# A change to a kernel

A Trainium2 kernel in raw Bass. Each change is traced through the code before it is run; then its result is given, and at the end why.

## The inputs

From the reference program:

~~~python
kernel_name = 'mk_metaformer_d1_conv_nhwc256_r4_6ef7ac'
~~~

The reference program's inputs, by name, type and shape:

~~~text
x: float32 [4, 48, 48, 64]
L0_conv_W_qkv: float32 [64, 192]
L0_conv_b_qkv: float32 [192]
L0_conv_W_proj: float32 [64, 64]
L0_conv_b_proj: float32 [64]
L0_ffn_router_w: float32 [8, 64]
L0_ffn_w1: float32 [8, 682, 64]
L0_ffn_w2: float32 [8, 64, 682]
L0_ffn_w3: float32 [8, 682, 64]
~~~

## The kernel

This version passes the check below. Parts that the changes do not touch are left out, as marked.

~~~python
from contextlib import ExitStack
import numpy as np
import concourse.bass as bass
from concourse import mybir
F32 = mybir.dt.float32
BF16 = mybir.dt.bfloat16
U32 = mybir.dt.uint32
U16 = mybir.dt.uint16
I32 = mybir.dt.int32
ALU = mybir.AluOpType
ACT = mybir.ActivationFunctionType
AX = mybir.AxisListType.X
P = 128
BATCH, SIDE, C = 4, 48, 64
HEADS, HD = 8, 8
WIN, DIL, SHIFT = 8, 2, 4
N = WIN * WIN
TOKENS = BATCH * SIDE * SIDE
TILES = TOKENS // P
PER_IMAGE = SIDE * SIDE // N
G = 4
GROUPS = TILES // G
QKV = 3 * C
E, H = 8, 682
FULL = H // P
REST = H - FULL * P
CHUNKS = FULL + 1
assert CHUNKS == 6
WCOLS = CHUNKS * P
RING = 4
HELD = 3
SLOTS = 384
SUB = SLOTS // P
EARLY = (1, 1, 1, 0, 0, 0)
OWN = 3
BEHIND = OWN + 2
SKIP = [EARLY.count(e) * SLOTS for e in range(E)]
REGION = TOKENS + SLOTS + max(SKIP)
MAX_TILES = 2 * TOKENS // SLOTS + E + len(EARLY)
assert EARLY[-1] == 0 and len(EARLY) == OWN + 3
ROW = C + 2
EPS_C, EPS_T = 1e-6, 1e-5
BIG = -1.0e30
THIRD, THIRD_SHIFT = 171, 9
assert SUB == 3 and all(x * THIRD >> THIRD_SHIFT == x // SUB for x in range(TOKENS // P + SUB + 1))
MASKED_PER_IMAGE = PER_IMAGE // 3
MASK_TILE = BATCH * (PER_IMAGE - MASKED_PER_IMAGE) // 2
LAG_SCORE, LAG_MAX, LAG_PT, LAG_PV, LAG_PV2, LAG_PROJ = 4, 4, 5, 5, 6, 8
GT = G * P
FILL_GROUPS = 5
DRAIN_GROUPS = 4
LAST_SENT = 4
FIRST_LAST = GROUPS - LAST_SENT
LAST_UNMASKED = FILL_GROUPS + E - 1
assert (LAST_UNMASKED + 1) * G == MASK_TILE + LAG_SCORE
FIRST_TILES = 5 * G
K_IDENT, K_ROPE, K_SUM, K_HEAD, K_VMASK, K_IOTA, K_BASE, K_SKIP, K_TIL = 0, 128, 256, 384, 388, 390, 398, 406, 414
K_COLS = 422
W_QK, W_V, W_BIAS, W_VBIAS = 0, 128, 192, 194
W_COLS = 195
B_IDENT, B_TRI, B_ONES, B_MASK = 0, 128, 256, 384
B_COLS = 448
def build(nc, x_win, x_res, w_qkv, w_proj, router, w13, w2, kf, kb, tok_id, pad_rows, out):
    ctx = ExitStack()
    with ctx:
        def sb(name, shape, dt=F32):
            return ctx.enter_context(nc.sbuf_tensor(name, shape, dt))
        def sem(name):
            return ctx.enter_context(nc.semaphore(name))
        rows_dram = nc.dram_tensor("expert_rows", (E * REGION, ROW), U32, kind="Internal").ap()
        x_all = sb("x_all", [P, TILES, C])
        res_all = sb("res_all", [P, TILES, C])
        wqkv_sb = sb("wqkv_sb", [P, W_COLS])
        wproj_sb = sb("wproj_sb", [C + 1, C])
        router_sb = sb("router_sb", [P, 2 * E])
        w2_sb = sb("w2_sb", [P, E, CHUNKS, C])
        consts = sb("consts", [P, K_COLS])
        constb = sb("constb", [P, B_COLS], BF16)
        tok_sb = sb("tok_sb", [P, TILES])
        pad_sb = sb("pad_sb", [P, SUB, ROW], U32)
        ident = consts[:, K_IDENT:K_IDENT + P]
# ... lines 82 to 101 left out
        xn = sb("xn", [P, G, 2, C])
        xt = sb("xt", [P, GT])
        q_st = sb("q_st", [P, GT])
        k_st = sb("k_st", [P, GT])
# ... lines 106 to 116 left out
        ln2_sq = sb("ln2_sq", [P, G, C])
        ln2_var = sb("ln2_var", [P, G])
        ln2_vare = sb("ln2_vare", [P, G])
        ln2_rstd = sb("ln2_rstd", [P, G])
        xn2 = sb("xn2", [P, G, C])
        xn2_t = sb("xn2_t", [P, 2, P])
        rows = sb("rows", [P, 2 + LAST_SENT, G, 2, ROW], U32)
        logits = sb("logits", [P, G, E])
        top = sb("top", [P, G, E])
        top_i = sb("top_i", [P, G, E], U32)
        top_if = sb("top_if", [P, G, 2])
        top_d = sb("top_d", [P, G, E])
        top_e = sb("top_e", [P, G, E])
        zsum = sb("zsum", [P, G])
        two = sb("two", [P, G])
        gden = sb("gden", [P, G])
        grec = sb("grec", [P, G])
        gates = sb("gates", [P, G, 2])
        chosen = sb("chosen", [P, G, 2, E])
        members = sb("members", [P, G, E], BF16)
        counted = sb("counted", [P, E], BF16)
        group_sum = sb("group_sum", [P, E])
        place = sb("place", [P, G, E])
        place2 = sb("place2", [P, G, 2, E])
        slot_f = sb("slot_f", [P, G, 2])
        slot_u = sb("slot_u", [P, 2 + LAST_SENT, G, 2], U32)
        filled = sb("filled", [P, E])
        unused = sb("unused", [P, E])
        late_base = sb("late_base", [P, E])
        cnt_f = sb("cnt_f", [P, E])
        cnt_i = sb("cnt_i", [P, E], I32)
        til_i = sb("til_i", [P, E], I32)
        til_s = sb("til_s", [P, E], I32)
        til_f = sb("til_f", [P, E])
        til_m = sb("til_m", [P, E])
        ends_f = sb("ends_f", [P, E])
        zero8 = sb("zero8", [P, E])
        minus_half = sb("minus_half", [P, G])
        ends_i = sb("ends_i", [P, E], I32)
        ends_mf = sb("ends_mf", [P, E])
        ends_m = sb("ends_m", [P, E], I32)
        padrow_f = sb("padrow_f", [P, E])
        padrow_i = sb("padrow_i", [P, E], I32)
        w13_sb = sb("w13_sb", [P, E, CHUNKS, P])
        xin = sb("xin", [P, SUB, C + ROW], U32)
        meta = sb("meta", [P, MAX_TILES + 1, SUB, 2], U32)
        token = sb("token", [P, SUB], U32)
        xs = sb("xs", [P, SLOTS])
        gate_h = sb("gate_h", [P, RING, SLOTS])
        hid = sb("hid", [P, CHUNKS, SLOTS])
        y_t = sb("y_t", [C, SLOTS])
        spare = sb("spare", [P, E])
        y_odd = sb("y_odd", [C, SLOTS])
        y_out = sb("y_out", [P, SUB, C])
        y_mid = sb("y_mid", [P, SUB - 1, C])
        y_early = sb("y_early", [P, OWN, SUB, C])
        banks = ctx.enter_context(nc.psum_tensor("bank", [P, 8, 512], F32))
        ps = [banks[:, i, :] for i in range(8)]
        ps_proj = ps[0][:, 0:G * C]
        ps_log = ps[1][:, 0:G * E]
        ps_xn2t = ps[6][:, 0:2 * P]
        ps_pos = ps[6][:, 2 * P:2 * P + G * E]
        ps_bias = ps[3][C:C + 1, 0:C]
        ps_pt = ps[4]
        ps_pv = ps[5][:, 0:G * 72]
        ps_q = ps_v = ps[6]
        ps_xt = ps_k = ps_sum = ps[7]
        ps_ot = ps[7][0:C, :]
        ps_filled = ps[6][:, 2 * P + G * E:2 * P + (G + 1) * E]
        ps_cnt = ps[6][:, 2 * P + (G + 1) * E:2 * P + (G + 2) * E]
        ps_h = [ps[2 * r][:, 0:SLOTS] for r in range(RING)]
        ps_g = [ps[2 * r + 1][:, 0:SLOTS] for r in range(RING)]
        rest = banks[:, 2 * (FULL % RING):2 * (FULL % RING) + 2, 0:SLOTS // 2]
        ps_x = ps_h[2]
        ps_y = ps_h[3]
        ps_yt = [ps_g[2][:, c * C:(c + 1) * C] for c in range(SUB)]
        ps_yt_all = ps_g[2][:, 0:SUB * C].rearrange("p (a c) -> p a c", c=C)
        ps_yt_mid = ps_g[2][:, C:SUB * C].rearrange("p (a c) -> p a c", c=C)
        c_in, cb_in = sem("float_consts_in"), sem("other_consts_in")
        x_in, res_in, rest_in = sem("first_x_in"), sem("first_residual_in"), sem("rest_in")
        s_half = sem("minus_half_set")
        s_dummy = sem("dummy_rows_stored")
        w_in, wr_in, we_in = sem("w_qkv_in"), sem("w_proj_and_router_in"), sem("expert_weights_in")
        init_s = sem("init_done")
        s_bias, s_biased = sem("v_bias_projected"), sem("proj_bias_done")
        s1sum, s1mean, s1c, s1sq, s1var, s1vare, s1rstd, s1xn = [sem("ln1_" + n) for n in ("sum", "mean", "c", "sq", "var", "vare", "rstd", "xn")]
        s_xt, s_xtc = sem("xt_ps"), sem("xt_sb")
        s_qk, s_qst, s_kst = sem("q_and_k_ps"), sem("q_rope_done"), sem("k_rope_done")
        s_sum, s_kbd = sem("k_sum_ps"), sem("k_bd_done")
        s_v, s_vbd = sem("v_ps"), sem("v_bd_done")
        s_score, s_max, s_sub, s_exp = sem("score_ps"), sem("max_done"), sem("sub_done"), sem("exp_done")
        s_pt, s_ptc = sem("pt_ps"), sem("pt_sb")
        s_pv, s_rden, s_att = sem("pv_ps"), sem("rden_done"), sem("att_done")
        s_ot, s_otc = sem("ot_ps"), sem("ot_sb")
        s_proj, s_t = sem("proj_ps"), sem("t_done")
        s_tout = sem("t_stored")
        s2sum, s2mean, s2c, s2sq, s2var, s2vare, s2rstd, s2xn = [sem("ln2_" + n) for n in ("sum", "mean", "c", "sq", "var", "vare", "rstd", "xn")]
        s_x2t, s_x2tc, s_log, s_logc = sem("xn2t_ps"), sem("xn2t_sb"), sem("logits_ps"), sem("logits_sb")
        s_max8, s_idx, s_idxf, s_topd, s_tope = sem("max8"), sem("idx8"), sem("idx_f"), sem("top_d"), sem("top_e")
        s_z, s_gden, s_grec, s_gates = sem("z_two"), sem("gate_den"), sem("gate_rec"), sem("gates_done")
        s_chosen, s_members, s_gsum, s_counted, s_tstep = sem("chosen_done"), sem("members_done"), sem("group_sum"), sem("counted_done"), sem("tile_count_step")
        s_pos, s_place, s_place2, s_slotf, s_slotu = sem("pos_ps"), sem("place"), sem("place2"), sem("slot_f"), sem("slot_u")
        s_rows, s_meta = sem("rows_done"), sem("rows_meta")
        s_scat = [sem("rows_scattered_" + n) for n in ("even", "odd")]
        s_pad = sem("pads_stored")
        s_cnt, s_tile = sem("count_ps"), sem("tile_counts")
        s_xin, s_x2, s_xs = sem("xin_in"), sem("x_ps"), sem("xs_sb")
        s_h, s_silu, s_hid = sem("h_and_g_ps"), sem("silu_done"), sem("hid_done")
        s_yc, s_yodd, s_ytsb, s_yt = sem("y_ps"), sem("y_odd_half_sb"), sem("y_sum_sb"), sem("yt_ps")
        s_yout = [sem(f"y_out_{c}") for c in range(SUB)]
        s_added = [sem(f"y_added_{c}") for c in range(SUB)]
        s_kept, s_mid = sem("meta_kept"), sem("y_mid_done")
        s_prepad, s_base = sem("early_rows_padded"), sem("late_base_step")
        s_yearly = sem("y_early_done")
        s_eadded = [sem(f"y_early_added_{c}") for c in range(SUB)]
        out_v = out[0:TOKENS, :].rearrange("(t p) c -> p t c", p=P)
        block = ctx.enter_context(nc.Block())
        def groups(eng, body, by_pairs=True):
            def ok(t):
                return not isinstance(t, int) or 0 <= t < TILES
            for g in range(FILL_GROUPS):
                body(g * G, ok, False, g % 2)
            for lo, hi, masked in ((FILL_GROUPS, LAST_UNMASKED + 1, False), (LAST_UNMASKED + 1, GROUPS - 1, True)):
                assert (hi - lo) % 2 == 0
                if by_pairs:
# ... lines 242 to 247 left out
            for g in range(GROUPS - 1, GROUPS + DRAIN_GROUPS):
                body(g * G, ok, True, g % 2)
        def tiles_of(tg):
            if isinstance(tg, int):
                return bass.ds(tg, G)
            return bass.ds(nc.s_assert_within(tg, 0, TILES - G, skip_runtime_bounds_check_because="the loops step through whole groups"), G)
        def after(eng, s, t, back, scale=1):
            v = (t - back + 1) * scale if scale != 1 else t - back + 1
            if not isinstance(v, int):
                eng.wait_ge(s, v)
            elif v > 0:
                eng.wait_ge(s, min(v, TILES * scale))
        def landed(eng, tg, k):
            v = (tg - k * G) * 16 + 2 * G * 16
            if not isinstance(v, int) or v > 0:
                eng.wait_ge(s_scat[k], v)
        def buffer(tg, par):
            g = tg // G if isinstance(tg, int) else -1
            return 2 + g - FIRST_LAST if g >= FIRST_LAST else par
        def hold(eng):
            eng.nop(nofuse=True)
        @block.sync
        def _(sp):
            sp.dma_start(x_all[:, 0:FIRST_TILES, :], x_win[:, 0:FIRST_TILES, :]).then_inc(x_in, 16)
            sp.dma_start(consts[:], kf).then_inc(c_in, 16)
            sp.dma_start(wqkv_sb[:], w_qkv).then_inc(w_in, 16)
            for dst, src in ((constb[:].bitcast(U16), kb), (tok_sb[:], tok_id), (pad_sb[:], pad_rows)):
                sp.dma_start(dst, src).then_inc(cb_in, 16)
# ... lines 276 to 288 left out
            def body(b, ok, masked, par):
                tg = b - 2 * G
                if ok(tg):
                    after(sp, s_t, tg, -(G - 1))
                    sp.dma_start(out_v[:, tiles_of(tg), :], res_all[:, tiles_of(tg), :]).then_inc(s_tout, 16)
            groups(sp, body)
            def pad_end(e):
                at = sp.value_load(padrow_i[0:1, e:e + 1], min_val=e * REGION, max_val=e * REGION + TOKENS + SKIP[e])
                sp.dma_start(rows_dram[bass.ds(at, SLOTS), :].rearrange("(c p) r -> p c r", p=P),
                             pad_sb[:]).then_inc(s_pad, 16)
# ... lines 299 to 314 left out
            for k in range(2):
                sp.wait_ge(s_scat[k], 16 * TILES)
            start = len(EARLY)
            for e in range(E):
# ... lines 319 to 340 left out
        def _(pe):
# ... lines 342 to 344 left out
            def scores(tg, pair_no, masked):
                after(pe, s_qst, tg, -(G - 1))
                after(pe, s_kbd, tg, -(G - 1))
                after(pe, s_sub, tg + 2 * pair_no + 1, G)
                if pair_no == 0:
                    after(pe, s_t, tg - 2 * G, -(G - 1))
                    after(pe, s_logc, tg - 3 * G, -(G - 1))
                hold(pe)
                if masked:
                    for x in range(2):
                        pe.matmul(ps[2 * pair_no + x], ident_b, mask_b.unsqueeze(1).to_broadcast([P, HEADS, N]), start=True, stop=False)
                for k in range(2):
                    for x in range(2):
                        heads = slice(x * C, (x + 1) * C)
                        for w in range(2):
                            toks = slice((2 * pair_no + k) * P + w * N, (2 * pair_no + k) * P + (w + 1) * N)
                            mm = pe.matmul(ps[2 * pair_no + x][w * N:(w + 1) * N, k * 2 * P:(k + 1) * 2 * P],
                                           q_st[heads, toks], k_bd[heads, :, toks], start=not masked, stop=not masked or k == 1)
                mm.then_inc(s_score, 2)
            def turn_probs(t, jt):
                after(pe, s_ptc, t, 1)
                after(pe, s_exp, t, 0)
                hold(pe)
                for pr in range(4):
                    mm = pe.transpose(ps_pt[:, pr * P:(pr + 1) * P], probs[:, jt % 2, 2 * pr:2 * pr + 2, :], ident)
                mm.then_inc(s_pt, 1)
            def weigh_values(t, jt):
                after(pe, s_ptc, t, 0)
                after(pe, s_vbd, t - jt, -(G - 1))
                if jt == 0:
                    after(pe, s_att, t - G, -(G - 1))
                hold(pe)
                for pr in range(4):
                    for w in range(2):
                        mm = pe.matmul(ps_pv[w * N:(w + 1) * N, jt * 72 + pr * 18:jt * 72 + (pr + 1) * 18],
                                       pt[:, jt % 2, pr, w * N:(w + 1) * N],
                                       v_bd[:, jt, w, pr, :], start=True, stop=True)
                mm.then_inc(s_pv, 1)
            def turn_rows(n):
                pe.wait_ge(s_xin, (n + 1) * 32)
                hold(pe)
                for c in range(SUB):
                    mm = pe.transpose(ps_x[:, c * P:(c + 1) * P],
                                      xin[:, c, 0:2 * C].bitcast(F32), ident)
                mm.then_inc(s_x2, 1)
            def hidden(n, e, c):
                q = n * CHUNKS + c
                first = isinstance(n, int) and n == 0
                if c == 0:
                    pe.wait_ge(s_xs, n + 1)
                if first and c == 0:
                    pe.wait_ge(s_sub, TILES)
                    pe.wait_ge(s_t, TILES)
                    pe.wait_ge(s_logc, TILES)
                if first and c == 2:
                    pe.wait_ge(s_att, TILES)
                if first and c == 3:
                    pe.wait_ge(s_place, TILES)
                    pe.wait_ge(s_tstep, 1)
                if c < 2 and not first:
                    pe.wait_ge(s_hid, q + HELD - 1)
                if c == 2 and isinstance(n, int) and n < OWN + 2:
                    if n >= 2:
                        pe.wait_ge(s_yearly, n - 1)
# ... lines 409 to 415 left out
                if c < FULL:
                    pe.matmul(ps_h[c % RING], w13_sb[0:C, e, c, :], xs[0:C, :], start=True, stop=True)
                    pe.matmul(ps_g[c % RING], w13_sb[C:2 * C, e, c, :], xs[C:2 * C, :], start=True, stop=True).then_inc(s_h, 1)
                else:
                    half = SLOTS // 2
                    pe.matmul(ps_h[c % RING][:, 0:half], w13_sb[0:C, e, c, :], xs[0:C, 0:half], start=True, stop=True)
                    pe.matmul(ps_g[c % RING][:, 0:half], w13_sb[C:2 * C, e, c, :], xs[C:2 * C, half:], start=True, stop=True).then_inc(s_h, 1)
            def down(n, e, pair_no):
                pe.wait_ge(s_hid, n * CHUNKS + (HELD + max(2 * pair_no + 2, RING)))
                hold(pe)
                for half in range(2):
                    c = 2 * pair_no + half
                    mm = pe.matmul(ps_y[half * C:(half + 1) * C, :], w2_sb[:, e, c, :], hid[:, c, :],
                                   start=(c < 2), stop=(c >= CHUNKS - 2))
                mm.then_inc(s_yc, 1)
            def turn_y(k, hid_free):
                pe.wait_ge(s_ytsb, k)
                pe.wait_ge(s_hid, hid_free)
                hold(pe)
                for c in range(SUB):
                    mm = pe.transpose(ps_yt[c], y_t[:, c * P:(c + 1) * P], ident[0:C, 0:C])
                mm.then_inc(s_yt, 1)
            def body(b, ok, masked, par):
                att_g, out_g, route, send = b - G, b - 2 * G, b - 3 * G, b - 4 * G
                if isinstance(b, int) and b == TILES + 3 * G:
                    pe.wait_ge(we_in, 32)
                    pe.wait_ge(s_ptc, TILES)
                    turn_rows(0)
                    for c in range(2):
                        hidden(0, EARLY[0], c)
                if isinstance(b, int) and b == G:
                    pe.wait_ge(wr_in, 32)
                    pe.matmul(ps_bias, wqkv_sb[0:C, W_VBIAS:W_VBIAS + 1], wproj_sb[0:C, :], start=True, stop=True).then_inc(s_bias, 1)
                if isinstance(b, int) and b == LAG_PROJ:
                    pe.wait_ge(cb_in, 48)
                if ok(att_g):
                    scores(att_g, 0, masked)
                if ok(b - LAG_PV2):
                    weigh_values(b - LAG_PV2, 2)
                if ok(b - LAG_PT):
                    turn_probs(b - LAG_PT, 3)
                if ok(b):
                    after(pe, s1xn, b, -(G - 1))
                    after(pe, s_kbd, b - G, -(G - 1))
                    hold(pe)
                    for g in range(G):
                        mm = pe.transpose(ps_xt[:, g * P:(g + 1) * P], xn[:, g, :, :], ident)
                    mm.then_inc(s_xt, G)
                if ok(b - LAG_PV):
                    weigh_values(b - LAG_PV, 3)
                if ok(att_g):
                    if isinstance(b, int) and b == G:
                        pe.wait_ge(s_biased, 1)
                    scores(att_g, 1, masked)
                    turn_probs(att_g, 0)
                if ok(send):
                    after(pe, s_members, send, -(G - 1))
                    pe.wait_ge(s_counted, send + G)
                    after(pe, s_vbd, att_g, -(G - 1))
                    hold(pe)
                    if isinstance(b, int) and b == TILES:
                        pe.matmul(ps_filled, ones_b, counted[:], start=True, stop=True)
                    pe.matmul(ps_pos, tri_b, members[:], start=True, stop=False)
                    for g in range(1, G):
                        pe.matmul(ps_pos[:, g * E:G * E], ones_b, members[:, 0:G - g, :], start=False, stop=False)
                    pe.matmul(ps_pos, ones_b, counted[:].unsqueeze(1).to_broadcast([P, G, E]), start=False, stop=True).then_inc(s_pos, G)
                if ok(out_g):
                    after(pe, s_att, out_g, -(G - 1))
                    after(pe, s_xtc, b, -(G - 1))
                    after(pe, s_kbd, b - G, -(G - 1))
                    hold(pe)
                    for g in range(G):
                        mm = pe.transpose(ps_ot[:, g * P:(g + 1) * P], att[:, g, :], ident)
                    mm.then_inc(s_ot, G)
                if ok(att_g):
                    weigh_values(att_g, 0)
                if ok(route):
                    after(pe, s2xn, route, -(G - 1))
                    after(pe, s_vbd, att_g, -(G - 1))
                    after(pe, s_place, send, -(G - 1))
                    hold(pe)
                    for m in range(2):
                        mm = pe.transpose(ps_xn2t[:, m * P:(m + 1) * P], xn2[:, 2 * m:2 * m + 2, :], ident)
                    mm.then_inc(s_x2t, G)
                if ok(att_g):
                    turn_probs(att_g + 1, 1)
                if ok(b):
                    after(pe, s_xtc, b, -(G - 1))
                    after(pe, s_otc, out_g, -(G - 1))
                    after(pe, s_vbd, b - G, -(G - 1))
                    after(pe, s_x2tc, route, -(G - 1))
                    after(pe, s_place, send, -(G - 1))
                    hold(pe)
                    pe.matmul(ps_q, wqkv_sb[0:C, W_QK:W_QK + P], xt[0:C, :], start=True, stop=True)
                    pe.matmul(ps_k, wqkv_sb[C:2 * C, W_QK:W_QK + P], xt[C:2 * C, :], start=True, stop=True).then_inc(s_qk, G)
                if ok(out_g):
                    after(pe, s_otc, out_g, -(G - 1))
                    after(pe, s_sub, att_g + 1, 0)
                    hold(pe)
                    for g in range(G):
                        mm = pe.matmul(ps_proj[:, g * C:(g + 1) * C], att_t[:, g * P:(g + 1) * P], wproj_sb[:], start=True, stop=True)
                    mm.then_inc(s_proj, G)
                if ok(route):
                    after(pe, s_x2tc, route, -(G - 1))
                    after(pe, s_sub, att_g + 1, 0)
                    hold(pe)
                    for m in range(2):
                        mm = pe.matmul(ps_log[:, m * 2 * E:(m + 1) * 2 * E], xn2_t[:, m, :], router_sb[:], start=True, stop=True)
                    mm.then_inc(s_log, G)
                if ok(b):
                    after(pe, s_kst, b, -(G - 1))
                    hold(pe)
                    pe.matmul(ps_sum, sum_twins, k_st[:], start=True, stop=True).then_inc(s_sum, G)
                if ok(att_g):
                    weigh_values(att_g + 1, 1)
                if ok(att_g):
                    turn_probs(att_g + 2, 2)
                if ok(b):
                    after(pe, s_qst, b, -(G - 1))
                    hold(pe)
                    for w in range(2 * G):
                        for half in range(2):
                            own = slice(half * C, (half + 1) * C)
                            mm = pe.matmul(ps_v[own, w * C:(w + 1) * C], xt[own, w * N:(w + 1) * N], wqkv_sb[own, W_V:W_V + C], start=True, stop=True)
                    mm.then_inc(s_v, G)
            groups(pe, body, by_pairs=False)
            pe.wait_ge(s_counted, TILES + G)
            after(pe, s_place, TILES - 1, 0)
            pe.matmul(ps_cnt, ones_b, counted[:], start=True, stop=True).then_inc(s_cnt, 1)
            def tile(n, e):
                for c in range(2 if isinstance(n, int) and n == 0 else 0, CHUNKS):
                    hidden(n, e, c)
                if isinstance(n, int) and n == 0:
                    pe.wait_ge(s_hid, HELD + 3)
                else:
                    turn_y(n, n * CHUNKS + (HELD + 3))
                turn_rows(n + 1)
                for pair_no in range(CHUNKS // 2):
                    down(n, e, pair_no)
            for n, e in enumerate(EARLY):
                tile(n, e)
            pe.wait_ge(s_tile, 2)
            start = len(EARLY)
            for e in range(E):
                end = pe.value_load(ends_i[0:1, e:e + 1], min_val=len(EARLY) + e + 1, max_val=MAX_TILES)
                with pe.Fori(start, end) as n:
                    tile(n, e)
                start = end
            turn_y(start, start * CHUNKS + HELD)
        @block.scalar
        def _(act):
            act.wait_ge(c_in, 16)
            act.wait_ge(init_s, 2)
            def normalize1(tg):
                after(act, s1rstd, tg, -(G - 1))
                after(act, s1c, tg, -(G - 1))
                after(act, s_xt, tg, 1)
                for g in range(G):
                    mm = act.activation(xn[:, g, :, :], ln1_c[:, g, :].unsqueeze(1).to_broadcast([P, 2, C]), ACT.Copy, scale=ln1_rstd[:, g:g + 1])
                mm.then_inc(s1xn, G)
            def normalize2(tg):
                after(act, s2rstd, tg, -(G - 1))
                after(act, s2c, tg, -(G - 1))
                after(act, s_x2t, tg, 1)
                after(act, s_rows, tg, 1)
                for g in range(G):
                    mm = act.activation(xn2[:, g, :], ln2_c[:, g, :], ACT.Copy, scale=ln2_rstd[:, g:g + 1])
                mm.then_inc(s2xn, G)
            def keep_turned(t, jt):
                after(act, s_pt, t, 0)
                after(act, s_pv, t, 2)
                act.activation(pt[:, jt % 2, :, :], ps_pt[:, :], ACT.Copy).then_inc(s_ptc, 1)
            def exponent(t, jt):
                after(act, s_sub, t, 0)
                act.activation(probs[:, jt % 2, :, :], probs[:, jt % 2, :, :], ACT.Exp).then_inc(s_exp, 1)
            def copy_rows(n):
                act.wait_ge(s_x2, n + 1)
                act.activation(xs[:], ps_x, ACT.Copy).then_inc(s_xs, 1)
            normalize1(0)
            def body(b, ok, masked, par):
                att_g, out_g, route, send = b - G, b - 2 * G, b - 3 * G, b - 4 * G
                if ok(b - LAG_PT):
                    keep_turned(b - LAG_PT, 3)
                if ok(b):
                    after(act, s_xt, b, -(G - 1))
                    after(act, s_v, b - G, -(G - 1))
                    act.activation(xt[:], ps_xt, ACT.Copy).then_inc(s_xtc, G)
                if ok(att_g):
                    exponent(att_g, 0)
                    after(act, s_v, att_g, -(G - 1))
                    after(act, s_pv, att_g - G, -(G - 1))
                    v = ps_v.rearrange("p (x d) -> p x d", d=2 * HD)
                    for h in range(2):
                        mm = act.activation(v_bd[:, :, :, :, h * HD:(h + 1) * HD].rearrange("p g w a d -> p (g w a) d"),
                                            v[:, :, h * HD:(h + 1) * HD], ACT.Copy, scale=v_mask[:, h:h + 1])
                    mm.then_inc(s_vbd, G)
                    keep_turned(att_g, 0)
                if ok(route):
                    normalize2(route)
                if ok(att_g):
                    exponent(att_g + 1, 1)
                if ok(out_g):
                    after(act, s_ot, out_g, -(G - 1))
                    after(act, s_proj, out_g, 1)
                    act.activation(att_t[0:C, :], ps_ot, ACT.Copy).then_inc(s_otc, G)
                if ok(route):
                    after(act, s_x2t, route, -(G - 1))
                    act.activation(xn2_t[:].rearrange("p a d -> p (a d)"), ps_xn2t, ACT.Copy).then_inc(s_x2tc, G)
                if ok(att_g):
                    keep_turned(att_g + 1, 1)
                if ok(route):
                    after(act, s_log, route, -(G - 1))
                    after(act, s_idx, route, 1)
                    act.activation(logits[:].rearrange("p a d -> p (a d)"), ps_log, ACT.Copy).then_inc(s_logc, G)
                    if isinstance(b, int) and b == TILES + 2 * G:
                        copy_rows(0)
                if ok(att_g):
                    exponent(att_g + 2, 2)
                if ok(b):
                    after(act, s_sum, b, -(G - 1))
                    after(act, s_score, b - G, -(G - 1))
                    for k in range(4):
                        mm = act.activation(k_bd[:, k, :], ps_sum, ACT.Copy, scale=head_mask[:, k:k + 1])
                    mm.then_inc(s_kbd, G)
                if ok(att_g):
                    keep_turned(att_g + 2, 2)
                if ok(att_g):
                    exponent(att_g + 3, 3)
                if ok(b + G):
                    normalize1(b + G)
                if ok(route):
                    after(act, s2xn, route, -(G - 1))
                    to = buffer(route, 1 - par)
                    if to < 2:
                        landed(act, route - 2 * G, to)
                    for k in range(2):
                        mm = act.activation(rows[:, to, :, k, 0:C].bitcast(F32), xn2[:], ACT.Copy)
                    mm.then_inc(s_rows, G)
                    after(act, s_topd, route, -(G - 1))
                    after(act, s_z, route, 1)
                    after(act, s_gates, route, 1)
                    act.activation(top_e[:], top_d[:], ACT.Exp).then_inc(s_tope, G)
            groups(act, body)
            act.activation(spare[:], ident[:, 0:E], ACT.Silu)
            def tile(n):
                for c in range(CHUNKS):
                    act.wait_ge(s_h, n * CHUNKS + (c + 1))
                    hold(act)
                    if c < FULL:
                        mm = act.activation(gate_h[:, c % RING, :], ps_h[c % RING], ACT.Silu)
                    else:
                        mm = act.activation(gate_h[0:C, c % RING, :].rearrange("p (a t) -> p a t", a=2), rest[0:C], ACT.Silu)
                    mm.then_inc(s_silu, 1)
                copy_rows(n + 1)
                if not isinstance(n, int) or n > 0:
                    act.wait_ge(s_ytsb, n)
                act.wait_ge(s_yc, (n + 1) * (CHUNKS // 2))
                hold(act)
                act.activation(y_odd[:], ps_y[C:2 * C, :], ACT.Copy).then_inc(s_yodd, 1)
            for n in range(len(EARLY)):
                tile(n)
            act.wait_ge(s_tile, 2)
            start = len(EARLY)
            for e in range(E):
                end = act.value_load(ends_i[0:1, e:e + 1], min_val=len(EARLY) + e + 1, max_val=MAX_TILES)
                with act.Fori(start, end) as n:
                    tile(n)
                start = end
        @block.vector
        def _(dve):
            dve.memset(att_t[C:C + 1, :], 1.0).then_inc(init_s, 1)
            dve.memset(hid[C:2 * C, FULL, :], 0.0)
            dve.memset(zero8[:], 0.0).then_inc(s_tile, 1)
            dve.memset(counted[:], 0.0).then_inc(s_counted, G)
            def ln1_total(tg):
                after(dve, s1mean, tg, 1)
                dve.reduce_sum(ln1_sum[:], x_all[:, tiles_of(tg), :], AX).then_inc(s1sum, G)
            def ln1_average(tg):
                after(dve, s1sum, tg, -(G - 1))
                after(dve, s1c, tg, 1)
                dve.tensor_scalar(ln1_mean[:], ln1_sum[:], 1.0 / C, None, ALU.mult).then_inc(s1mean, G)
            def ln1_center_squares(tg):
                after(dve, s1c, tg, -(G - 1))
                after(dve, s1var, tg, 1)
                dve.tensor_tensor(ln1_sq[:], ln1_c[:], ln1_c[:], ALU.mult).then_inc(s1sq, G)
            def ln1_squares(tg):
                after(dve, s1sq, tg, -(G - 1))
                dve.reduce_sum(ln1_var[:], ln1_sq[:], AX).then_inc(s1var, G)
            def ln1_variance(tg):
                after(dve, s1var, tg, -(G - 1))
                after(dve, s1rstd, tg, 1)
                dve.tensor_scalar(ln1_vare[:], ln1_var[:], 1.0 / C, EPS_C, ALU.mult, ALU.add).then_inc(s1vare, G)
            def ln2_total(tg):
                after(dve, s_t, tg, -(G - 1))
                dve.reduce_sum(ln2_sum[:], res_all[:, tiles_of(tg), :], AX).then_inc(s2sum, G)
            def ln2_average(tg):
                after(dve, s2sum, tg, -(G - 1))
                after(dve, s2c, tg, 1)
                dve.tensor_scalar(ln2_mean[:], ln2_sum[:], 1.0 / C, None, ALU.mult).then_inc(s2mean, G)
            def ln2_center(tg):
                after(dve, s2mean, tg, -(G - 1))
                after(dve, s2xn, tg, 1)
                dve.tensor_tensor(ln2_c[:], res_all[:, tiles_of(tg), :], ln2_mean[:].unsqueeze(2).to_broadcast([P, G, C]), ALU.subtract).then_inc(s2c, G)
            def ln2_center_squares(tg):
                after(dve, s2c, tg, -(G - 1))
                after(dve, s2var, tg, 1)
                dve.tensor_tensor(ln2_sq[:], ln2_c[:], ln2_c[:], ALU.mult).then_inc(s2sq, G)
            def ln2_squares(tg):
                after(dve, s2sq, tg, -(G - 1))
                dve.reduce_sum(ln2_var[:], ln2_sq[:], AX).then_inc(s2var, G)
            def ln2_variance(tg):
                after(dve, s2var, tg, -(G - 1))
                after(dve, s2rstd, tg, 1)
                dve.tensor_scalar(ln2_vare[:], ln2_var[:], 1.0 / C, EPS_T, ALU.mult, ALU.add).then_inc(s2vare, G)
            def pick(tg):
                after(dve, s_logc, tg, -(G - 1))
                hold(dve)
                for g in range(G):
                    mm = dve.max(top[:, g, :], logits[:, g, :])
                mm.then_inc(s_max8, G)
            def pick_numbers(tg):
                after(dve, s_max8, tg, -(G - 1))
                hold(dve)
                for g in range(G):
                    mm = dve.max_index(top_i[:, g, :], top[:, g, :], logits[:, g, :])
                mm.then_inc(s_idx, G)
                after(dve, s_tope, tg, 1)
                dve.tensor_tensor(top_d[:], top[:], top[:, :, 0:1].to_broadcast([P, G, E]), ALU.subtract).then_inc(s_topd, G)
            def as_float(tg):
                after(dve, s_idx, tg, -(G - 1))
                dve.tensor_copy(top_if[:], top_i[:, :, 0:2]).then_inc(s_idxf, G)
            def mark_chosen(tg):
                after(dve, s_idxf, tg, -(G - 1))
                dve.tensor_tensor(chosen[:], iota8.unsqueeze(1).unsqueeze(1).to_broadcast([P, G, 2, E]),
                                  top_if[:].unsqueeze(3).to_broadcast([P, G, 2, E]), ALU.is_equal).then_inc(s_chosen, G)
            def mark_members(tg):
                after(dve, s_chosen, tg, -(G - 1))
                after(dve, s_pos, tg, 1)
                dve.tensor_tensor(members[:], chosen[:, :, 0, :], chosen[:, :, 1, :], ALU.add).then_inc(s_members, G)
            def sum_members(tg):
                after(dve, s_members, tg, -(G - 1))
                dve.wait_ge(s_counted, tg + G)
                dve.reduce_sum(group_sum[:], members[:].rearrange("p g e -> p e g"), AX).then_inc(s_gsum, G)
            def find_late_base():
                dve.wait_ge(s_pos, FIRST_LAST * G + G)
                dve.tensor_tensor(filled[:], ps_filled, early_rows, ALU.max).then_inc(s_base, 1)
                dve.wait_ge(s_base, 1)
                dve.tensor_tensor(unused[:], filled[:], ps_filled, ALU.subtract).then_inc(s_base, 1)
                dve.wait_ge(s_base, 2)
                dve.tensor_tensor(late_base[:], unused[:], region_base, ALU.add).then_inc(s_base, 1)
                dve.wait_ge(s_base, 3)
            def place_rows(tg):
                after(dve, s_pos, tg, -(G - 1))
                dve.wait_ge(s_counted, tg + G)
                after(dve, s_gsum, tg, -(G - 1))
                base = late_base[:] if isinstance(tg, int) and tg >= FIRST_LAST * G else region_base
                dve.tensor_tensor(place[:].rearrange("p g e -> p (g e)"), ps_pos, base.unsqueeze(1).to_broadcast([P, G, E]), ALU.add).then_inc(s_place, G)
                dve.tensor_tensor(counted[:], counted[:], group_sum[:], ALU.add).then_inc(s_counted, G)
            def keep_chosen(tg):
                after(dve, s_place, tg, -(G - 1))
                dve.tensor_tensor(place2[:], chosen[:], place[:].unsqueeze(2).to_broadcast([P, G, 2, E]), ALU.mult).then_inc(s_place2, G)
            def slots(tg):
                after(dve, s_place2, tg, -(G - 1))
                after(dve, s_slotu, tg, 1)
                dve.reduce_sum(slot_f[:], place2[:], AX).then_inc(s_slotf, G)
            def gate_sums(tg):
                after(dve, s_tope, tg, -(G - 1))
                dve.reduce_sum(zsum[:], top_e[:], AX)
                dve.reduce_sum(two[:], top_e[:, :, 0:2], AX).then_inc(s_z, G)
            def gate_divisor(tg):
                after(dve, s_z, tg, -(G - 1))
                dve.scalar_tensor_tensor(out=gden[:], in0=zsum[:], scalar=1e-9, in1=two[:], op0=ALU.mult, op1=ALU.add).then_inc(s_gden, G)
            def gate_reciprocal(tg):
                after(dve, s_gden, tg, -(G - 1))
                dve.reciprocal(grec[:], gden[:]).then_inc(s_grec, G)
            def gate_values(tg):
                after(dve, s_grec, tg, -(G - 1))
                after(dve, s_meta, tg, 1)
                dve.tensor_tensor(gates[:], top_e[:, :, 0:2], grec[:].unsqueeze(2).to_broadcast([P, G, 2]), ALU.mult).then_inc(s_gates, G)
            def fill_last(tg):
                to = buffer(tg, 0)
                after(dve, s_gates, tg, -(G - 1))
                after(dve, s_slotf, tg, -(G - 1))
                m = rows[:, to, :, :, C:ROW]
                dve.tensor_copy(slot_u[:, to, :, :], slot_f[:]).then_inc(s_slotu, G)
                dve.tensor_copy(m.bitcast(F32)[:, :, :, 0], gates[:])
                dve.tensor_copy(m[:, :, :, 1], tok_sb[:, tiles_of(tg)].unsqueeze(2).to_broadcast([P, G, 2])).then_inc(s_meta, G)
            def soften(t, jt):
                after(dve, s_score, t, 0)
                unit, k = jt // 2 * 2, jt % 2 * 2 * P
                sc = banks[:, unit:unit + 2, k:k + 2 * P].rearrange("p x (h k) -> p x h k", k=N)
                top_s = smax[:, jt % 2, :].rearrange("p (x h) -> p x h", x=2)
                dve.reduce_max(top_s, sc, AX).then_inc(s_max, 1)
                after(dve, s_max, t, 0)
                after(dve, s_pt, t, 2)
                dve.tensor_tensor(probs[:, jt % 2, :, :].rearrange("p (x h) k -> p x h k", x=2), sc,
                                  top_s.unsqueeze(3).to_broadcast([P, 2, HEADS // 2, N]), ALU.subtract).then_inc(s_sub, 1)
            def rotate(tg, src, dst, which, table, s_done, s_read, last_read):
                after(dve, s_qk, tg, -(G - 1))
                after(dve, s_read, last_read, -(G - 1))
                dve.scalar_tensor_tensor(out=dst[:].rearrange("p (w n) -> p w n", n=N), in0=src.rearrange("p (w n) -> p w n", n=N),
                                         scalar=wqkv_sb[:, W_BIAS + which:W_BIAS + which + 1],
                                         in1=table.unsqueeze(1).to_broadcast([P, 2 * G, N]), op0=ALU.add, op1=ALU.mult).then_inc(s_done, G)
            dve.wait_ge(x_in, 16)
# ... lines 820 to 831 left out
            def body(b, ok, masked, par):
                new, att_g, out_g, route, send = b + G, b - G, b - 2 * G, b - 3 * G, b - 4 * G
                if isinstance(b, int) and b == FIRST_TILES - 2 * G:
                    dve.wait_ge(rest_in, 32)
                if isinstance(b, int) and b == LAG_PROJ:
                    dve.wait_ge(res_in, 16)
                if isinstance(b, int) and b == G:
                    dve.wait_ge(s_bias, 1)
                    dve.tensor_tensor(wproj_sb[C:C + 1, :], ps_bias, wproj_sb[C:C + 1, :], ALU.add).then_inc(s_biased, 1)
# ... lines 841 to 857 left out
                if ok(att_g):
                    soften(att_g + 1, 1)
                if ok(send):
                    if isinstance(b, int) and b == TILES:
                        find_late_base()
                    place_rows(send)
                    gate_sums(send)
                    keep_chosen(send)
                    gate_divisor(send)
                    slots(send)
                    gate_reciprocal(send)
                if ok(new):
                    ln1_center_squares(new)
                if ok(send):
                    gate_values(send)
                    if isinstance(b, int) and b >= TILES:
                        fill_last(send)
                if ok(att_g):
                    soften(att_g + 2, 2)
                if ok(b):
                    rotate(b, ps_k, k_st, 1, rope_k, s_kst, s_sum, b - G)
                if ok(new):
                    ln1_squares(new)
# ... lines 881 to 887 left out
                if ok(b):
                    rotate(b, ps_q, q_st, 0, rope_q, s_qst, s_score, b - G)
                if ok(out_g):
                    ln2_average(out_g)
# ... lines 892 to 946 left out
            def meta_slot(m, back):
                if isinstance(m, int):
                    return bass.ds(m + BEHIND - back, 1)
                return bass.ds(nc.s_assert_within(m + (BEHIND - back), 0, MAX_TILES, skip_runtime_bounds_check_because="one slot for each tile"), 1)
            def keep_meta(m):
                dve.wait_ge(s_xin, m * 32 + (BEHIND + 1) * 32)
                hold(dve)
                slot = meta_slot(m, 0)
                dve.tensor_copy(meta[:, slot, :, :].rearrange("p a s w -> p (a s) w").bitcast(U16), xin[:, :, 2 * C:C + ROW].bitcast(U16)).then_inc(s_kept, 1)
            def send_mid(m, c):
                slot = meta_slot(m, 2)
                dve.wait_ge(s_mid, m + 1)
                if not isinstance(m, int) or m > 0:
                    dve.wait_ge(s_added[c], m * 16)
                hold(dve)
                dve.tensor_copy(token[:, c:c + 1].bitcast(U16), meta[:, slot, c, 1:2].rearrange("p a w -> p (a w)").bitcast(U16))
                dve.tensor_copy(y_out[:, c, :], y_mid[:, c - 1, :]).then_inc(s_yout[c], 1)
            def tail_early(m):
                k = m + BEHIND
                dve.wait_ge(s_yt, k)
                dve.wait_ge(s_kept, k)
                hold(dve)
                gates_of = meta[:, k - 1, :, 0:1].bitcast(F32)
                dve.tensor_tensor(y_early[:, k - 1, :, :], ps_yt_all, gates_of.to_broadcast([P, SUB, C]), ALU.mult).then_inc(s_yearly, 1)
            def tail(m):
# ... lines 972 to 978 left out
                dve.tensor_tensor(y_mid[:], ps_yt_mid, gates_of.to_broadcast([P, SUB - 1, C]), ALU.mult).then_inc(s_mid, 1)
                if not isinstance(m, int) or m > -1:
                    dve.wait_ge(s_added[0], m * 16 + 16)
                hold(dve)
# ... lines 983 to 985 left out
            def sum_halves(m):
                dve.wait_ge(s_yodd, m + (BEHIND + 1))
                hold(dve)
                dve.tensor_tensor(y_t[:], y_odd[:], ps_y[0:C, :], ALU.add).then_inc(s_ytsb, 1)
            def tile(m):
                for c in range(CHUNKS):
# ... lines 992 to 998 left out
                    mm.then_inc(s_hid, 1)
                    if c in (1, 3) and (not isinstance(m, int) or m >= 0):
                        send_mid(m, 1 + c // 2)
                keep_meta(m + 1)
                if not isinstance(m, int) or m > OWN - BEHIND:
                    tail(m)
                elif m > -BEHIND:
# ... lines 1006 to 1023 left out
        def _(pool):
# ... lines 1025 to 1027 left out
            def center(tg):
                after(pool, s1mean, tg, -(G - 1))
                after(pool, s1xn, tg, 1)
                pool.tensor_tensor(ln1_c[:], x_all[:, tiles_of(tg), :], ln1_mean[:].unsqueeze(2).to_broadcast([P, G, C]), ALU.subtract).then_inc(s1c, G)
            def root(rstd, vare, s_vare, s_rstd, s_norm, tg):
                after(pool, s_vare, tg, -(G - 1))
                after(pool, s_norm, tg, 1)
                pool.tensor_tensor(rstd[:], vare[:], minus_half[:], ALU.pow).then_inc(s_rstd, G)
            def scatter(spar, picks, done):
                for i in picks:
                    pool.indirect_dma_start(rows_dram, bass.IndirectOffsetOnAxis(ap=slot_u[:, spar, i // 2, i % 2:i % 2 + 1], axis=0),
                                            rows[:, spar, i // 2, i % 2, :], None).then_inc(s_scat[done], 16)
            def softened(tg, j):
                after(pool, s_sub, tg + j, 0)
                hold(pool)
            def pause(tg, k, n):
                pool.wait_ge(s_scat[k], (tg - k * G) * 16 + n * 16)
                hold(pool)
# ... lines 1046 to 1060 left out
            def body(b, ok, masked, par):
                if isinstance(b, int) and b == FIRST_TILES - 2 * G:
                    pool.wait_ge(rest_in, 32)
                if isinstance(b, int) and b == 4 * G:
                    pool.wait_ge(cb_in, 48)
                    pool.wait_ge(s_prepad, 16 * sum(SKIP) // SLOTS)
                new, att_g, out_g, route, send, sent = b + G, b - G, b - 2 * G, b - 3 * G, b - 4 * G, b - 5 * G
                drain = isinstance(b, int) and b >= TILES
                if ok(route) and not (drain and b > TILES):
                    root(ln2_rstd, ln2_vare, s2vare, s2rstd, s2xn, route)
                if ok(sent) and not (drain and b > TILES):
                    softened(att_g, 0)
                    scatter(1 - par, (6,), 1 - par)
                if ok(new):
                    center(new)
                if ok(sent) and not (drain and b > TILES):
                    scatter(1 - par, (7,), 1 - par)
                if ok(send) and drain:
                    to = buffer(send, par)
                    after(pool, s_slotu, send, -(G - 1))
                    after(pool, s_meta, send, -(G - 1))
                    after(pool, s_rows, send, -(G - 1))
                    hold(pool)
                    scatter(to, (0, 1, 2, 3), par)
                    pause(send, par, 4)
                    scatter(to, (4, 5), par)
                    if ok(out_g):
                        root(ln2_rstd, ln2_vare, s2vare, s2rstd, s2xn, out_g)
                    scatter(to, (6, 7), par)
                    pause(send, par, 8)
                elif ok(send):
                    fill_meta(send, par)
                    scatter(par, (0, 1), par)
                    softened(att_g, 2)
                    scatter(par, (2,), par)
                if ok(new):
                    root(ln1_rstd, ln1_vare, s1vare, s1rstd, s1xn, new)
                if ok(send) and not drain:
                    scatter(par, (3,), par)
                    softened(att_g, 3)
                    scatter(par, (4, 5), par)
            groups(pool, body)
            def add_early(t):
                pool.wait_ge(s_yearly, t + 1)
                for c in range(SUB):
                    if t > 0:
                        pool.wait_ge(s_eadded[c], 16 * t)
                    hold(pool)
                    pool.indirect_dma_start(out, bass.IndirectOffsetOnAxis(ap=meta[:, t, c, 1:2], axis=0),
                                            y_early[:, t, c, :], None, compute_op=ALU.add).then_inc(s_eadded[c], 16)
            def add_rows(m):
                for c in range(SUB):
                    pool.wait_ge(s_yout[c], m + (BEHIND + 2))
                    hold(pool)
                    pool.indirect_dma_start(out, bass.IndirectOffsetOnAxis(ap=token[:, c:c + 1], axis=0),
                                            y_out[:, c, :], None, compute_op=ALU.add).then_inc(s_added[c], 16)
# ... lines 1117 to 1162 left out
def constants():
# ... lines 1164 to 1189 left out
    kb[:, B_MASK:B_MASK + N] = np.where(region[tok][:, None] != region[None, :], BIG, 0)
    tok_id = (np.arange(TILES)[None, :] * P + np.arange(P)[:, None]).astype(np.float32)
    pad = np.zeros((P, SUB, ROW), np.uint32)
    pad[:, :, ROW - 1] = TOKENS + np.arange(SUB)[None, :] * P + np.arange(P)[:, None]
    return kf, (kb.view(np.uint32) >> 16).astype(np.uint16), tok_id, pad
def kernel(x, L0_conv_W_qkv, L0_conv_b_qkv, L0_conv_W_proj, L0_conv_b_proj, L0_ffn_router_w, L0_ffn_w1, L0_ffn_w2, L0_ffn_w3):
# ... lines 1196 to 1216 left out
    for which in range(2):
        own = slice(which * C, (which + 1) * C)
        w_qkv[own, W_QK:W_QK + P] = wq[:, which * C + twins]
        w_qkv[own, W_V:W_V + C] = wq[:, 2 * C:]
        w_qkv[:, W_BIAS + which] = bq[which * C + twins]
    w_qkv[0:C, W_VBIAS] = bq[2 * C:]
    kf, kb, tok_id, pad = constants()
    arrays = {
        "x_win": flat[src].reshape(TILES, P, C).transpose(1, 0, 2).copy(), "x_res": flat[dst].reshape(TILES, P, C).transpose(1, 0, 2).copy(),
        "w_qkv": w_qkv,
        "w_proj": np.concatenate([np.asarray(L0_conv_W_proj), np.asarray(L0_conv_b_proj)[None, :]], 0),
# ... lines 1228 to 1230 left out
    args = {n: nc.dram_tensor(n, a.shape, mybir.dt.from_np(a.dtype), kind="ExternalInput").ap() for n, a in arrays.items()}
    out = nc.dram_tensor("out", (TOKENS + SLOTS, C), F32, kind="ExternalOutput").ap()
# ... lines 1233 to 1239 left out
~~~

## The check

Each version is built for the chip and then run in the instruction-level simulator with its race detector on. The run must end, and the outputs must be finite and agree with the reference within bounds. A version can fail by a data race, a semaphore race, a deadlock, NaN or inf, wrong values, a read of memory that it has not written, or a refusal by the build. The simulator fills memory that was never written with NaN and refuses most reads of bytes that still belong to an earlier tile.

## Change 1, to the kernel above

~~~diff
--- before.py
+++ after.py
@@ -174,7 +174,7 @@
         ps = [banks[:, i, :] for i in range(8)]
         ps_proj = ps[0][:, 0:G * C]
         ps_log = ps[1][:, 0:G * E]
-        ps_xn2t = ps[6][:, 0:2 * P]
+        ps_xn2t = ps[1][:, 2 * P:4 * P]
         ps_pos = ps[6][:, 2 * P:2 * P + G * E]
         ps_bias = ps[3][C:C + 1, 0:C]
         ps_pt = ps[4]
@@ -489,25 +489,23 @@
                     mm.then_inc(s_ot, G)
                 if ok(att_g):
                     weigh_values(att_g, 0)
+                if ok(b):
+                    after(pe, s_xtc, b, -(G - 1))
+                    after(pe, s_otc, out_g, -(G - 1))
+                    after(pe, s_vbd, b - G, -(G - 1))
+                    after(pe, s_place, send, -(G - 1))
+                    hold(pe)
+                    pe.matmul(ps_q, wqkv_sb[0:C, W_QK:W_QK + P], xt[0:C, :], start=True, stop=True)
+                    pe.matmul(ps_k, wqkv_sb[C:2 * C, W_QK:W_QK + P], xt[C:2 * C, :], start=True, stop=True).then_inc(s_qk, G)
+                if ok(att_g):
+                    turn_probs(att_g + 1, 1)
                 if ok(route):
                     after(pe, s2xn, route, -(G - 1))
-                    after(pe, s_vbd, att_g, -(G - 1))
-                    after(pe, s_place, send, -(G - 1))
+                    after(pe, s_sub, att_g + 1, 0)
                     hold(pe)
                     for m in range(2):
                         mm = pe.transpose(ps_xn2t[:, m * P:(m + 1) * P], xn2[:, 2 * m:2 * m + 2, :], ident)
                     mm.then_inc(s_x2t, G)
-                if ok(att_g):
-                    turn_probs(att_g + 1, 1)
-                if ok(b):
-                    after(pe, s_xtc, b, -(G - 1))
-                    after(pe, s_otc, out_g, -(G - 1))
-                    after(pe, s_vbd, b - G, -(G - 1))
-                    after(pe, s_x2tc, route, -(G - 1))
-                    after(pe, s_place, send, -(G - 1))
-                    hold(pe)
-                    pe.matmul(ps_q, wqkv_sb[0:C, W_QK:W_QK + P], xt[0:C, :], start=True, stop=True)
-                    pe.matmul(ps_k, wqkv_sb[C:2 * C, W_QK:W_QK + P], xt[C:2 * C, :], start=True, stop=True).then_inc(s_qk, G)
                 if ok(out_g):
                     after(pe, s_otc, out_g, -(G - 1))
                     after(pe, s_sub, att_g + 1, 0)
@@ -610,27 +608,25 @@
                                             v[:, :, h * HD:(h + 1) * HD], ACT.Copy, scale=v_mask[:, h:h + 1])
                     mm.then_inc(s_vbd, G)
                     keep_turned(att_g, 0)
-                if ok(route):
-                    normalize2(route)
-                if ok(att_g):
-                    exponent(att_g + 1, 1)
                 if ok(out_g):
                     after(act, s_ot, out_g, -(G - 1))
                     after(act, s_proj, out_g, 1)
                     act.activation(att_t[0:C, :], ps_ot, ACT.Copy).then_inc(s_otc, G)
+                if ok(att_g):
+                    exponent(att_g + 1, 1)
+                if ok(route):
+                    normalize2(route)
+                if ok(att_g):
+                    keep_turned(att_g + 1, 1)
                 if ok(route):
                     after(act, s_x2t, route, -(G - 1))
                     act.activation(xn2_t[:].rearrange("p a d -> p (a d)"), ps_xn2t, ACT.Copy).then_inc(s_x2tc, G)
                 if ok(att_g):
-                    keep_turned(att_g + 1, 1)
+                    exponent(att_g + 2, 2)
                 if ok(route):
                     after(act, s_log, route, -(G - 1))
                     after(act, s_idx, route, 1)
                     act.activation(logits[:].rearrange("p a d -> p (a d)"), ps_log, ACT.Copy).then_inc(s_logc, G)
-                    if isinstance(b, int) and b == TILES + 2 * G:
-                        copy_rows(0)
-                if ok(att_g):
-                    exponent(att_g + 2, 2)
                 if ok(b):
                     after(act, s_sum, b, -(G - 1))
                     after(act, s_score, b - G, -(G - 1))
~~~

### Trace

1. The diff, hunk by hunk.
 - Hunk 1: `ps_xn2t` moves from bank 6 columns 0..255 to bank 1 columns 256..511.
 - Hunk 2 (PE): the q/k matmuls (banks 6, 7) move ahead of `turn_probs(att_g + 1, 1)`, and the xn2 transposes go behind it. The transposes drop their `s_vbd` and `s_place` waits and gain `s_sub` for att_g+1. The q/k block drops `s_x2tc`.
 - Hunk 3 (ACT): the `att_t` copy, `exponent(1)`, `normalize2`, `keep_turned(1)`, the `xn2_t` copy and `exponent(2)` are reordered, the last now ahead of the logits copy. The lines `if isinstance(b, int) and b == TILES + 2 * G: copy_rows(0)` go out.

2. Bank 1, free before the transposes? Take b=40: att_g=36, route=28. Scores pair 0 fills banks 0 and 1 for tiles 36 and 37. `soften` with jt 0 and 1 has `unit = 0`, so it reads those two banks. The new `after(pe, s_sub, att_g + 1, 0)` waits for s_sub ≥ 38, meaning both readers are done. At b=80, att_g+1=77 and the wait is clamped to 72. The access is ordered.

3. Bank 1, free after the transposes? ACT's `xn2_t` copy increments `s_x2tc`, and the `ps_log` matmuls wait for it. The logits copy increments `s_logc`. At b=44 scores pair 0 waits `s_logc` on tg-3G = 40-12 = 28, value 32, which is exactly route 28. ACT issues the xn2_t copy before the logits copy, and the log matmuls wait for that copy's completion. `ps_log` covers columns 0..31, apart from 256..511, and bank 1 sees no PE write beside an ACT read. Closed.

4. Bank 6 without `s_x2tc`: q now meets only `ps_pos` and `ps_v`. The q/k block keeps `after(pe, s_place, send, ...)` and `after(pe, s_vbd, b - G, ...)`, which cover both readers. Bank 7: `s_xtc` and `s_otc` stay, and the xt transposes earlier waited for `s_kbd` of b-G. Closed.

5. Could the new ACT order make a cycle in a middle trip? At b=40, the otc copy needs `s_ot`, and PE issues those transposes before any wait on exponent 1. `keep_turned(37,1)` needs `turn_probs(37,1)`, whose exponent comes earlier on ACT. The xn2_t copy needs the transposes, which need s2xn (earlier on ACT) and s_sub 38. `exponent(38,2)` needs `soften(att_g + 2, 2)`. Between soften 1 and soften 2, DVE's printed lines handle `send` and ln1 and none waits for this trip's `s_logc`. The `pick` call lies in left-out lines. Placed before soften 1, it would already have been a cycle in the passing code, because the log matmuls waited for `s_sub` of att_g+1. No cycle here on the printed lines.

6. The removed call: who now writes `xs` for tile 0? `copy_rows(n)` is `act.wait_ge(s_x2, n + 1)` followed by `act.activation(xs[:], ps_x, ACT.Copy).then_inc(s_xs, 1)`. Its remaining call is `copy_rows(n + 1)` in ACT's `tile(n)`, whose first use is n=0 and therefore row set 1. ACT's stretch from `normalize1(0)` through its expert loops is printed without a gap, and no other call appears there.

7. Running the handover: TILES = 9216/128 = 72 and G=4. PE at b=84 reaches `turn_rows(0)`, which increments s_x2 to 1, then `hidden(0, EARLY[0], 0)`. There, `if c == 0: pe.wait_ge(s_xs, n + 1)` asks for s_xs ≥ 1. ACT finishes `groups`, runs the spare Silu and enters `tile(0)`. Its first instruction is `act.wait_ge(s_h, 1)`, before the loop over c and before `copy_rows(1)`.
 `s_h` is incremented only by `hidden`'s gate matmul, which lies behind PE's wait on s_xs. PE waits for ACT and ACT waits for PE.

8. Does anything else raise s_xs? No other printed line increments it. `hidden` is partly left out, but its printed s_xs wait precedes its matmuls. PE also stops before the b=84 `ps_pos` matmuls for send=68, so DVE's `place_rows(68)` waits for s_pos as well, and pool then waits for the last slots. No engine can break the cycle.

9. Ranking: the PSUM move and the reordering are ordered by printed waits, and no earlier race follows from them. The missing first increment of `s_xs` is certain on every schedule. The forecast is a hang when PE first enters the experts: PE at s_xs ≥ 1, ACT at s_h ≥ 1.

Verdict before the run: it deadlocks (chance of passing: 3 in 100).

### Result

The version deadlocked.

~~~text
DeadlockException: Deadlock detected!
simulate(): machine quiescent with 5 timeline(s) still parked — deadlock:
  Core 0: PE waits for ACT, ACT waits for PE.
  The program has branches, so an instruction said to be still to come may never run.
  Core 0: PE is stuck at I-1963 (EventSemaphore, just before kernel.py:417): xs_sb (Sem184) is 0 and must be >= 1. ACT I-3683 (Activation, kernel.py:591) would add 1, but comes 12 instructions after I-3665, where ACT is stuck; 13 more instructions would add to it.
  Core 0: ACT is stuck at I-3665 (EventSemaphore, just before kernel.py:661): h_and_g_ps (Sem185) is 0 and must be >= 1. PE I-1966 (Matmult, kernel.py:418) would add 1, but comes 3 instructions after I-1963, where PE is stuck; 83 more instructions would add to it.
  Core 0: DVE is stuck at I-5474 (EventSemaphore, just before kernel.py:768): pos_ps (Sem170) is 68 and must be >= 72. PE I-1978 (Matmult, kernel.py:481) would add 4, but comes 12 instructions after I-1963, where PE is stuck.
  Core 0: SP is stuck at I-162 (DMACopy, kernel.py:307): meta_kept (Sem198) is 0 and must be >= 1. DVE I-5534 (TensorCopy, kernel.py:951) would add 1, but comes 41 instructions after I-5474, where DVE is stuck; 14 more instructions would add to it.
  Core 0: PL is stuck at I-7483 (EventSemaphore, just before kernel.py:1034): slot_u (Sem174) is 68 and must be >= 72. DVE I-5495 (TensorCopy, kernel.py:796) would add 4, but comes 17 instructions after I-5474, where DVE is stuck.
~~~

## Trying a fix

Steps 6 and 7 found it. PE I-1963 is `hidden`'s wait for `xs_sb` ≥ 1; ACT I-3665 is `tile(0)`'s wait for `h_and_g_ps` ≥ 1. The `s_xs` increment ACT still has to come, I-3683, is `copy_rows(1)`. The deleted `copy_rows(0)` must return ahead of `tile(0)`.

~~~diff
--- before.py
+++ after.py
@@ -628,4 +628,6 @@
                     after(act, s_idx, route, 1)
                     act.activation(logits[:].rearrange("p a d -> p (a d)"), ps_log, ACT.Copy).then_inc(s_logc, G)
+                    if isinstance(b, int) and b == TILES + 2 * G:
+                        copy_rows(0)
                 if ok(b):
                     after(act, s_sum, b, -(G - 1))
~~~

At b=80 the copy follows the last logits copy, so `s_logc` reaches 72 before ACT waits for `turn_rows(0)`; `exponent` calls are already over there, so its move changes nothing. `s_xs` then reaches 1 and PE goes on. Without q/k blocks after b=68, `ps_pos` reuse rests on `s_counted`, which DVE raises behind each `place` read. The remaining risk is a race in the moved bank 1 accesses or a cycle through left-out DVE lines, neither visible in the printed waits. Chance of passing: 90 in 100.

The patched version passed the check.

The run confirms that the restored `copy_rows(0)` breaks the cycle and that the moved `ps_xn2t`, the reordering and the dropped waits hold in the simulator; the patched version was not run on a chip, and no hunk of the change was tested alone. The patch cures the fault and adds no order beyond the lost call's own. It takes back only the deletion of the call; the bank move, the reordering and the dropped waits stay. The printed code shows no second place to mend.

## Why change 1 failed

A wait needs an increment that does not itself lie behind that wait, directly or through another engine. The rule comes from the code and the message. Before the change, the guarded `copy_rows(0)` at b = 80 protected the handover: it waits for `s_x2`, which PE raises at b = 84 without needing ACT's later work. A chip would hang too, since the Trainium skill lists unsatisfiable semaphore waits as a cause of hangs.

The trace in hindsight. The trace's forecast was right. Steps 6 and 7 decided it, by asking who still raises `s_xs` to 1.

Step 7 is false in one detail: the wait is not "before the loop over c". `act.wait_ge(s_h, n * CHUNKS + (c + 1))` stands inside that loop and asks for 1 in its c = 0 trip; the cycle is the same.

Step 5 rested partly on left-out DVE lines about `pick`. Step 3 tested the bank 1 handover at b = 44 only, not the trips at b = 76 and 80, where `scores` is skipped. There the transposes' wait for `s2xn` orders them, because ACT issues `normalize2` of one trip behind the logits copy of the trip before. The patched version keeps the bank move and the reordering and passed, which settles both doubts for the simulator.

To carry over. When a change reorders blocks that carry a one-off guarded call, check that the call survives, and for a copy-ahead such as `copy_rows(n + 1)` name who supplies trip 0 and raises its semaphore.
